# A change to a kernel

A Trainium2 kernel in raw Bass. Each change is traced through the code before it is run; then its result is given, and at the end why.

## The inputs

The reference program's inputs, by name, type and shape:

~~~text
x: float32 [128, 128, 256]
adj: float32 [128, 128, 128]
L0_gnn_W_t: float32 [256, 256]
L0_gnn_b_t: float32 [256]
L0_gnn_W_h: float32 [256, 256]
L0_gnn_theta: float32 [256, 256]
L1_gnn_w_se: float32 [3, 256]
L1_gnn_b_se: float32 [3]
L1_gnn_conv1_w: float32 [256, 256, 1]
L1_gnn_bn1_g: float32 [256]
L1_gnn_bn1_b: float32 [256]
L1_gnn_bn1_m: float32 [256]
L1_gnn_bn1_v: float32 [256]
L1_gnn_conv2_w: float32 [256, 256, 17]
L1_gnn_bn2_g: float32 [256]
L1_gnn_bn2_b: float32 [256]
L1_gnn_bn2_m: float32 [256]
L1_gnn_bn2_v: float32 [256]
L1_gnn_w_msg: float32 [256, 256]
L1_gnn_b_msg: float32 [256]
L1_gnn_w_ih: float32 [768, 512]
L1_gnn_b_ih: float32 [768]
L1_gnn_w_hh: float32 [768, 256]
L1_gnn_b_hh: float32 [768]
~~~

## The kernel

This version passes the check below. Parts that the changes do not touch are left out, as marked.

~~~python
from contextlib import ExitStack
import numpy as np
import concourse.bass as bass
from concourse import mybir
F32 = mybir.dt.float32
F32R = mybir.dt.float32r
ALU = mybir.AluOpType
ACT = mybir.ActivationFunctionType
P = 128
D = 256
KD = D // P
EPS = 1e-5
TAPS = 17
L = P + TAPS // 2
SLOTS = L // 2
REST = (L - P) // 2
CW = 64
CHUNKS = D // CW
def reached(eng, sem, count):
    if isinstance(count, int) and count <= 0:
        return
    eng.wait_ge(sem, count)
def pipeline(eng, units, stages, step, peeled=0, unroll=2):
    first = max(stages, peeled)
    first += -first % unroll
    for i in range(first):
        step(i, i % unroll, i // unroll, lambda s, i=i: 0 <= i - s < units)
    with eng.Fori(first // unroll, units // unroll) as block:
        for u in range(unroll):
# ... lines 30 to 36 stand in the diff
    RING = 4
    PIECES = 4
# ... lines 39 to 49 stand in the diff
        bt_raw = sb("bt_raw", [P, D])
        bt_hr = sb("bt_hr", [P, D], F32R)
        bt_h = sb("bt_h", [P, D])
        bt_l = sb("bt_l", [P, D])
        bt_rows = sb("bt_rows", [P, 2, D], F32R)
        ones0 = sb("ones0", [P, P])
# ... lines 56 to 61 stand in the diff
        xh = sb("xh", [P, 2, KD, 2 * P], F32R)
        xl = sb("xl", [P, 2, KD, 2 * P], F32R)
        ah = sb("ah", [P, 2, 2, P], F32R)
        al = sb("al", [P, 2, 2, P], F32R)
        fh = sb("fh", [P, 2, 2, D], F32R)
        fl = sb("fl", [P, 2, 2, D], F32R)
# ... lines 68 to 80 left out
        neg_half = sb("neg_half", [P, 4])
# ... lines 82 to 85 left out
        dw = sb("dw", [ROWS, GW], F32R)
        tr = sb("tr", [P, TC])
# ... lines 88 to 99 stand in the diff
        s_wl = sem("weights_low")
        s_in = [sem(f"x_adj_loaded{b}") for b in range(RING)]
        s_xn = [sem(f"x_nodes_loaded{b}") for b in range(RING)]
# ... lines 103 to 130 left out
        s_tr = sem("taps_loaded")
        s_th = sem("taps_high")
        s_tl = sem("taps_low")
        s_ts = sem("taps_stored")
# ... lines 135 to 145 stand in the diff
            sp.dma_start(bt_raw[:, :], b_t.partition_broadcast(P)).then_inc(s_w, 16)
            sp.dma_start(mk[:, :], masks).then_inc(s_w, 16)
            sp.dma_start(dw_raw[:, :], dft_w).then_inc(s_w, 16)
# ... lines 149 to 197 stand in the diff
            nc.scalar.activation(w_hi[:, :, :], w_raw[:, :, :], ACT.Copy).then_inc(s_wh, 1)
            nc.scalar.activation(bt_hr[:, :], bt_raw[:, :], ACT.Copy).then_inc(s_wh, 1)
            nc.scalar.activation(dw_hi[:, :], dw_raw[:, :], ACT.Copy).then_inc(s_wh, 1)
            act.wait_ge(s_k, 3)
            nc.scalar.activation(ones[:, :], ones0[:, :], ACT.Copy).then_inc(s_wh, 1)
# ... lines 203 to 208 stand in the diff
                        reached(act, s_hom, p2 - 1)
# ... lines 210 to 223 stand in the diff
                    reached(act, s_ex, p)
                    nc.scalar.activation(below[:, :, :], mix[:, u], ACT.Relu, scale=-1.0).then_inc(s_below, 1)
                    reached(act, s_below, p + 1)
                    reached(act, s_res, p)
                    nc.scalar.activation(ex[:, :, :], below[:, :, :], ACT.Exp, scale=-1.0).then_inc(s_ex, 1)
                if live(1):
                    p = i - 1
                    r = (n - 1) % RING
# ... lines 232 to 239 stand in the diff
                    reached(act, s_hom, p - 1)
# ... lines 241 to 250 stand in the diff
                if live(2):
# ... lines 252 to 259 stand in the diff
                    reached(act, s_out[v], (p - v) * 8)
                    nc.scalar.activation(x1t[:, v], ps_t[:, :, :], ACT.Copy).then_inc(s_x1t, 1)
# ... lines 262 to 270 stand in the diff
            nc.gpsimd.memset(ident[:, :], 0.0).then_inc(s_k, 1)
            nc.gpsimd.memset(neg_half[:, :], -0.5).then_inc(s_k, 1)
            nc.gpsimd.memset(eps[:, :], EPS).then_inc(s_k, 1)
            pool.wait_ge(s_k, 4)
            nc.gpsimd.affine_select(out=ident[:, :], in_=ident[:, :], compare_op=ALU.not_equal, fill=1.0,
                                    base=0, pattern=[[-1, P]], channel_multiplier=1).then_inc(s_k, 1)
# ... lines 277 to 282 stand in the diff
                        reached(pool, s_diff, i - 3)
# ... lines 284 to 294 left out
                if live(4):
# ... lines 296 to 299 left out
                    nc.gpsimd.tensor_tensor(res[:, u], ex[:, :, :], xn[:, n % RING], ALU.add).then_inc(s_res, 1)
                if live(1):
                    p = i - 1
# ... lines 303 to 309 stand in the diff
            dve.wait_ge(s_wh, 3)
            nc.vector.tensor_tensor(w_lo[:, :, :], w_raw[:, :, :], w_hi[:, :, :].bitcast(F32), ALU.subtract).then_inc(s_wl, 1)
            nc.vector.scalar_tensor_tensor(dw[:, :], dw_hi[:, :].bitcast(F32), mk[0:ROWS, 3:4], dw_raw[:, :],
                                           ALU.mult, ALU.add).then_inc(s_wl, 1)
            nc.vector.tensor_tensor(bt_l[:, :], bt_raw[:, :], bt_hr[:, :].bitcast(F32), ALU.subtract).then_inc(s_wl, 1)
            nc.vector.tensor_scalar(bt_h[:, :], bt_hr[:, :].bitcast(F32), mk[:, 0:1], None, ALU.mult).then_inc(s_wl, 1)
            dve.wait_ge(s_wl, 4)
            for b in range(2):
                nc.vector.scalar_tensor_tensor(bt_rows[:, b], bt_l[:, :], mk[:, 1:2], bt_h[:, :], ALU.mult, ALU.add).then_inc(s_wl, 1)
# ... lines 319 to 325 stand in the diff
                    nc.vector.tensor_scalar(sums_eps[:, u, 0:2], ps_deg[:, :, 0], 1e-6, None, ALU.add).then_inc(s_dege, 1)
                if live(5):
                    reached(dve, s_x1, p5 - 1)
                    reached(dve, s_res, p5 + 1)
                    nc.vector.scalar_tensor_tensor(y[:, v], mix[:, v], 0.0, res[:, v], ALU.max, ALU.add).then_inc(s_y, 1)
# ... lines 331 to 368 left out
                if live(2):
                    reached(dve, s_het, p2 + 1)
                    reached(dve, s_hom, p2 - 1)
                    for b in range(2):
# ... lines 373 to 384 stand in the diff
            pe.wait_ge(s_wh, 4)
            pe.wait_ge(s_k, 5)
# ... lines 387 to 398 stand in the diff
                    if b == 0:
                        reached(pe, s_xl, p2 + 1)
                        reached(pe, s_fl, p2 - 1)
                        reached(pe, s_mix, p2 - 1)
                    for t, (xx, ww, c) in enumerate(terms):
                        last = nc.tensor.matmul(ps_hh[:, 2 * u + b, :], xx[:, u, c, b * P:b * P + P], ww[:, c, 0:2 * D],
                                                start=(t == 0), stop=(t == len(terms) - 1))
                    last.then_inc(s_proj, 1)
                if live(2):
                    reached(pe, s_al, p2 + 1)
                    reached(pe, s_x1t, i - 7)
                    for b in range(2):
                        nc.tensor.matmul(ps_deg[:, b], al[:, u, b], ones[:, 0:2], start=True, stop=False)
# ... lines 412 to 419 stand in the diff
                    reached(pe, s_diff, p)
                    for b in range(2):
# ... lines 422 to 433 stand in the diff
                    reached(pe, s_x1t, p)
                    reached(pe, s_dege, p2 + 1 if live(2) else pairs)
                    for b in range(2):
                        for c in range(KD):
                            last = nc.tensor.transpose(ps_t[:, c, b * P:b * P + P], x1[:, v, b, c * P:c * P + P], ident[:, :])
                    last.then_inc(s_xp, 1)
                if live(2):
                    reached(pe, s_gd, p2)
                    nc.tensor.matmul(ps_g.rearrange("p b d -> p (b d)"), ones[:, :], bt_rows.rearrange("p b d -> p (b d)"), start=True, stop=False)
                    for b in range(2):
                        for t, (xx, ww, c) in enumerate(terms):
# ... lines 445 to 485 stand in the diff
        hh = sb("hh", [P, 2, B, D], F32R)
        hl = sb("hl", [P, 2, B, D], F32R)
# ... lines 488 to 500 stand in the diff
        s_c1 = sem("conv1_done")
# ... lines 502 to 505 left out
        s_xs = sem("spectrum_summed")
# ... lines 507 to 529 stand in the diff
                    reached(pool, s_xh, p + 1)
                    reached(pool, s_c1, p - 1)
                    nc.gpsimd.tensor_tensor(xl[:, (u - 1) % 2], x[:, r], xh[:, (u - 1) % 2].bitcast(F32), ALU.subtract).then_inc(s_xl, 1)
# ... lines 533 to 546 stand in the diff
                    for b in range(B):
                        reached(act, s_f, B * p + b + 1)
                        reached(act, s_xs, B * (p - 1) + b + 1)
                        nc.scalar.activation(rest[:, b], ps_f[:, b, :, L:2 * L], ACT.Copy).then_inc(s_fr, 1)
                if live(1):
                    p, r = i - 1, (u - 1) % RING
                    at_block = k if r <= u else k - 1
                    reached(act, s_x[r], (at_block + 1) * 16)
                    reached(act, s_c1, p - 1)
                    nc.scalar.activation(xh[:, (u - 1) % 2], x[:, r], ACT.Copy).then_inc(s_xh, 1)
                if live(2):
                    p, r = i - 2, (u - 2) % RING
                    reached(act, s_c1, p + 1)
                    reached(act, s_f, B * (p - 1))
                    nc.scalar.activation(hh[:, u % 2], ps_c[:, r], ACT.Relu).then_inc(s_hh, 1)
# ... lines 562 to 597 stand in the diff
                                                ps_f[:, b, :, 0:L], rest[:, b], ALU.add).then_inc(s_xs, 1)
                if live(2):
                    p, r = i - 2, (u - 2) % RING
                    reached(dve, s_hh, p + 1)
                    reached(dve, s_f, B * (p - 1))
                    nc.vector.scalar_tensor_tensor(hl[:, u % 2], ps_c[:, r], 0.0, hh[:, u % 2].bitcast(F32), ALU.max, ALU.subtract).then_inc(s_hl, 1)
# ... lines 604 to 620 stand in the diff
                        passes = [q for c in range(KD) for q in ((xl, w_h, c), (xh, w_l, c), (xh, w_h, c))]
                        for t, (xx, ww, c) in enumerate(passes):
                            last = nc.tensor.matmul(ps_c[:, r, b], xx[:, v, c, nodes], ww[:, c], start=False,
                                                    stop=(b == B - 1 and t == len(passes) - 1))
                    last.then_inc(s_c1, 1)
                if live(3):
                    p, v = i - 3, (u - 3) % 2
                    reached(pe, s_hl, p + 1)
                    for b in range(B):
                        reached(pe, s_xs, B * (p - 1) + b + 1)
                        for c in range(KD):
                            nc.tensor.matmul(ps_f[:, b, c, 0:2 * L], hh[:, v, b, c * P:c * P + P], f.rearrange("p s d -> p (s d)"), start=True, stop=False)
# ... lines 633 to 656 stand in the diff
        s_yc = sem("products_copied")
# ... lines 658 to 663 left out
        STAGES = 4
        UNROLL = BUFS * SPLIT
        assert REST == BUFS
        def place(s):
            return x_spec[:, :, bass.ds(s, 1)].rearrange("p c o r g -> p c (o r g)")
        def is_rest(s):
            return isinstance(s, int) and s < REST
# ... lines 671 to 681 stand in the diff
                        reached(sp, s_yl, s + 1)
                        for part, rows in enumerate((yh, yl)):
                            sp.dma_start(y_rest[part, :, 2 * s:2 * s + 2], rows[:, s % 2].bitcast(F32)).then_inc(s_rest[s % 2], 16)
                    else:
                        reached(sp, s_ys, s)
                        sp.dma_start(y_spec[bass.ds(2 * s - 2 * REST, 2)].rearrange("d g c -> g d c"), place(s)).then_inc(s_out, 16)
# ... lines 688 to 745 left out
            def step(i, u, k, live):
                if live(2):
                    s, b, v = i - 2, (u - 2) % BUFS, (u - 2) % SPLIT
                    reached(pe, s_wl, s + 1)
                    if isinstance(s, int) and s == BUFS:
                        pe.wait_ge(s_yc, 1)
                    reached(pe, s_ys, s - BUFS)
                    re, im, both = slice(0, 1), slice(1, 2), slice(0, 2)
                    if isinstance(s, int) and s == 0:
                        three_passes(ps[:, b, 0, re], 0, v, re, True, True)
                        three_passes(ps[:, b, 0, im], 1, v, im, True, True).then_inc(s_m, 1)
                    else:
                        three_passes(ps[:, b, 0], 0, v, both, True, False)
                        three_passes(ps[:, b, 0, im], 1, v, re, False, True)
                        three_passes(ps[:, b, 1, re], 1, v, im, True, True).then_inc(s_m, 1)
            pipeline(pe, SLOTS, STAGES, step, unroll=UNROLL)
def phase_c(nc, G, x1_t, y_spec, y_rest, dft_i, dft_r, bn2, masks, adj_t, w_ih, w_hh, w_ms, b_ih, b_hh, b_msg, b_se, form, y_n):
    B = 4
    T = B * P
# ... lines 765 to 768 left out
    with ExitStack() as ctx:
        def sb(name, shape, dt=F32):
            return ctx.enter_context(nc.sbuf_tensor("c_" + name, shape, dt))
        def sem(name):
            return ctx.enter_context(nc.semaphore("c_" + name))
# ... lines 774 to 790 left out
        ident = sb("ident", [P, P])
        neg_half = sb("neg_half", [P, B])
# ... lines 793 to 798 left out
        bn = sb("bn", [P, 4, KD])
# ... lines 800 to 804 left out
        mk = sb("mk", [P, 5])
        yf = sb("yf", [P, 2, B, D])
        yr = sb("yr", [RR, 2, D], F32R)
        yh = sb("yh", [P, B, D], F32R)
        yl = sb("yl", [P, B, D], F32R)
# ... lines 810 to 825 left out
        aa = sb("aa", [P, B, P])
# ... lines 827 to 830 left out
        tr, rr, hn, npre, nn, tz, xa, nb = (work[:, n] for n in range(8))
# ... lines 832 to 837 left out
        shift = sb("shift", [P, B])
# ... lines 839 to 845 left out
        s_w = sem("message_weights_loaded")
        s_wg = [sem("w_hh_loaded"), sem("w_ih_loaded")]
        s_b = sem("biases_loaded")
        s_wh = sem("weights_high")
        s_wl = sem("weights_low")
        s_c = sem("constants")
# ... lines 852 to 870 left out
        s_ch = sem("xconv_high")
        s_cl = sem("xconv_low")
# ... lines 873 to 893 left out
        s_tr = sem("r_tanh")
# ... lines 895 to 911 left out
        ah, al = ahl[:, :, 0], ahl[:, :, 1]
# ... lines 913 to 957 left out
        def _(act):
# ... lines 959 to 976 left out
            def step(i, u, k, live):
# ... lines 978 to 990 left out
                if live(4):
# ... lines 992 to 994 left out
                    for b in range(B):
                        nc.scalar.activation(yo[:, b], ps_y[:, b], ACT.Identity, bias=shift[:, b:b + 1],
                                             scale=rstd[:, b:b + 1]).then_inc(s_yo, 1)
# ... lines 998 to 1062 left out
            def step(i, u, k, live):
                if live(4):
                    go = i - 4
                    reached(pool, s_ve, go + 1)
                    reached(pool, s_yo, B * go)
                    nc.gpsimd.tensor_tensor(rstd[:, :], var_eps[:, :], neg_half[:, :], ALU.pow).then_inc(s_rstd, 1)
# ... lines 1069 to 1242 left out
        def _(pe):
# ... lines 1244 to 1250 left out
            def gate(bank, v, which, j, own, inputs, sums_of=None, ahead_of_last=None):
                cols = slice(which * D + j * P, which * D + j * P + P)
                out = ps_g[:, bank, :]
                terms = []
# ... lines 1255 to 1365 left out
def masks():
# ... lines 1367 to 1377 left out
def transforms():
    nodes = spectrum(np.arange(P))
    taps = spectrum(TAPS // 2 - np.arange(TAPS))
# ... lines 1381 to 1383 left out
    back = 2.0 / L * spectrum(np.arange(P)).T
# ... lines 1385 to 1390 left out
def kernel(**inputs):
# ... lines 1392 to 1395 left out
    G = x.shape[0]
# ... lines 1397 to 1400 left out
    def bn(layer):
        return vector(np.concatenate([a[f"L1_gnn_bn{layer}_{v}"] for v in "gbmv"]), 4)
    nodes, taps, back, over = transforms()
# ... lines 1404 to 1409 left out
        "w_c1": tiles(a["L1_gnn_conv1_w"][:, :, 0]),
# ... lines 1411 to 1432 left out
    x1_t = nc.dram_tensor("x1_t", (P, KD, G * P), F32, kind="Internal").ap()
    taps_s = nc.dram_tensor("taps_s", (16, 3, 2 * TAPS * 2048), F32, kind="Internal").ap()
    w_spec = nc.dram_tensor("w_spec", (KD * CHUNKS, P, L, CW), F32, kind="Internal").ap()
# ... lines 1436 to 1446 stand in the diff
    return r.results[0]["out_y"].reshape(P, G, D).transpose(1, 0, 2)
~~~

## The check

Each version is built for the chip and then run in the instruction-level simulator with its race detector on. The run must end, and the outputs must be finite and agree with the reference within bounds. A version can fail by a data race, a semaphore race, a deadlock, NaN or inf, wrong values, a read of memory that it has not written, or a refusal by the build. The simulator fills memory that was never written with NaN and refuses most reads of bytes that still belong to an earlier tile.

## Change 1, to the kernel above

~~~diff
--- before.py
+++ after.py
@@ -30,7 +30,18 @@
             step(block * unroll + u, u, block, lambda s: True)
     for i in range(units - units % unroll, units + stages - 1):
         step(i, i % unroll, i // unroll, lambda s, i=i: 0 <= i - s < units)
-def phase_a(nc, G, x_n, x_t, adj_t, w0, b_t, masks, x1_t, taps, taps_s, dft_w, w_spec):
+def written_out(units, stages, step, unroll, lead=0):
+    for i in range(-lead, units + stages - 1):
+        step(i, i % unroll, i // unroll, lambda s, i=i: 0 <= i - s < units)
+def kept(keep):
+    half = KD * D
+    w_h = keep[:, 0:half].rearrange("p (c o) -> p c o", c=KD).bitcast(F32R)
+    w_l = keep[:, half:2 * half].rearrange("p (c o) -> p c o", c=KD).bitcast(F32R)
+    shift_rows = keep[:, 2 * half:3 * half].rearrange("p (b d) -> p b d", b=2).bitcast(F32R)
+    f = keep[:, 3 * half:3 * half + 2 * L].rearrange("p (s l) -> p s l", s=2).bitcast(F32R)
+    ones = keep[:, 3 * half + 2 * L:3 * half + 2 * L + P].bitcast(F32R)
+    return w_h, w_l, shift_rows, f, ones
+def phase_a(nc, G, x_n, x_t, adj_t, w0, b_t, masks, x1_t, taps, taps_s, dft_w, w_spec, w_c1, bn1, dft_f, keep, s_spec):
     pairs = G // 2
     ROWS = 3 * 2 * TAPS
     GW = 2 * L
@@ -39,11 +50,13 @@
     PL = L // PIECES
     TB = 4
     TC = 2 * TAPS * TB * 4 * P // P
+    LEAD = TB
     with ExitStack() as ctx:
         def sb(name, shape, dt=F32):
             return ctx.enter_context(nc.sbuf_tensor("a_" + name, shape, dt))
         def sem(name):
             return ctx.enter_context(nc.semaphore("a_" + name))
+        spec = sb("spec", [P, 2, L, CW])
         w_raw = sb("w_raw", [P, KD, 3 * D])
         w_hi = sb("w_hi", [P, KD, 3 * D], F32R)
         w_lo = sb("w_lo", [P, KD, 3 * D], F32R)
@@ -56,6 +69,20 @@
         ones = sb("ones", [P, P], F32R)
         ident = sb("ident", [P, P])
         mk = sb("mk", [P, 5])
+        c_raw = sb("c_raw", [P, KD, D])
+        c_scaled = sb("c_scaled", [P, KD, D])
+        bn = sb("bn", [P, 4, KD])
+        ve = sb("ve", [P, KD])
+        rs = sb("rs", [P, KD])
+        scale = sb("scale", [P, KD])
+        mscale = sb("mscale", [P, KD])
+        shift = sb("shift", [P, KD])
+        diag = sb("diag", [P, 2, KD, P])
+        shift_h = sb("shift_h", [P, D], F32R)
+        shift_l = sb("shift_l", [P, D])
+        shift_m = sb("shift_m", [P, D])
+        f_raw = sb("f_raw", [P, L])
+        c_h, c_l, shift_rows, f, ones_kept = kept(keep)
         xt = sb("xt", [P, RING, KD, 2 * P])
         at = sb("at", [P, RING, 2, P])
         xn = sb("xn", [P, RING, 2, D])
@@ -88,12 +115,12 @@
         th = sb("th", [P, TC], F32R)
         tl = sb("tl", [P, TC], F32R)
         gs = sb("gs", [ROWS, RING, 4, P], F32R)
-        spec = sb("spec", [P, 2, L, CW])
         ps_hh = ctx.enter_context(nc.psum_tensor("a_ps_hh", [P, 4, 2 * D], F32))
         ps_g = ctx.enter_context(nc.psum_tensor("a_ps_g", [P, 2, D], F32))
         ps_hom = ctx.enter_context(nc.psum_tensor("a_ps_hom", [P, 2, D], F32))
         ps_t = ctx.enter_context(nc.psum_tensor("a_ps_t", [P, KD, 2 * P], F32))
         ps_w = ctx.enter_context(nc.psum_tensor("a_ps_w", [P, 2 * D], F32))
+        ps_scale, ps_shift = ps_w[:, 0:D], ps_w[:, D:2 * D]
         ps_deg = ps_t[:, 0, 0:4].rearrange("p (b two) -> p b two", b=2)
         s_w = sem("weights_loaded")
         s_wh = sem("weights_high")
@@ -135,11 +162,18 @@
         s_gs = [sem(f"taps_stacked{b}") for b in range(RING)]
         s_gm = sem("spectra_made")
         s_gw = sem("spectra_copied")
-        s_spec = [sem("spectra_stored0"), sem("spectra_stored1")]
+        s_cw = sem("spectrum_weights_loaded")
+        s_cn = sem("normalisation_steps")
+        s_rs = sem("normalisation_rsqrt")
+        s_bc = sem("normalisation_on_all_partitions")
+        s_ch = sem("spectrum_weights_high")
+        s_cl = sem("spectrum_weights_low")
         block = ctx.enter_context(nc.Block())
         STAGES = 8
         UNROLL = 16
         assert pairs == KD * (D // 8) and UNROLL * 8 == 2 * CW
+        def taps_live(i):
+            return lambda s: 0 <= i + LEAD - s < pairs
         @block.sync
         def _(sp):
             sp.dma_start(w_raw[:, :, :], w0).then_inc(s_w, 16)
@@ -149,49 +183,55 @@
             def step(i, n, k, live):
                 u = n % 2
                 v = 1 - u
+                t, tn, tk = i + LEAD, (i + LEAD) % UNROLL, (i + LEAD) // UNROLL
+                ahead = taps_live(i)
                 if live(0):
                     r = n % RING
                     reached(sp, s_xl, i - RING + 1)
                     reached(sp, s_al, i - RING + 1)
                     sp.dma_start(xt[:, r], x_t[:, :, bass.ts(i, 2 * P)]).then_inc(s_in[r], 16)
                     sp.dma_start(at[:, r], adj_t[:, bass.ts(i, 2 * P)].rearrange("p (b m) -> p b m", b=2)).then_inc(s_in[r], 16)
-                    if n % TB == 0:
-                        m = k * (UNROLL // TB) + n // TB
-                        here = taps[bass.ds(m, 1)]
-                        reached(sp, s_tl, m)
-                        sp.dma_start(tr[:, :], here.rearrange("o p c -> (o p) c")).then_inc(s_tr, 16)
+                if ahead(0) and tn % TB == 0:
+                    m = t // TB
+                    here = taps[bass.ds(m, 1)]
+                    reached(sp, s_tl, m)
+                    sp.dma_start(tr[:, :], here.rearrange("o p c -> (o p) c")).then_inc(s_tr, 16)
                 if live(4):
                     p = i - 4
                     reached(sp, s_res, p - RING + 1)
                     sp.dma_start(xn[:, n % RING], x_n[:, bass.ts(p, 2 * D)].rearrange("p (b d) -> p b d", b=2)).then_inc(s_xn[n % RING], 16)
-                    if n % TB == 0:
-                        m = k * (UNROLL // TB) + n // TB - 1
-                        here = taps_s[bass.ds(m, 1)]
-                        reached(sp, s_tl, m + 1)
-                        for copy, part in enumerate((th, tl, th)):
-                            sp.dma_start(here[:, copy].rearrange("o (p c) -> (o p) c", p=P), part[:, :].bitcast(F32)).then_inc(s_ts, 16)
-                if live(6):
-                    q, r = i - 6, (n - 6) % RING
-                    m, at_step = k * (UNROLL // TB) + (n - 6) // TB, (n - 6) % TB
+                if ahead(4) and tn % TB == 0:
+                    m = t // TB - 1
                     here = taps_s[bass.ds(m, 1)]
+                    reached(sp, s_tl, m + 1)
+                    for copy, part in enumerate((th, tl, th)):
+                        sp.dma_start(here[:, copy].rearrange("o (p c) -> (o p) c", p=P), part[:, :].bitcast(F32)).then_inc(s_ts, 16)
+                if ahead(6):
+                    q, r = t - 6, (t - 6) % RING
+                    m, at_step = (t - 6) // TB, (t - 6) % TB
+                    here = taps_s[bass.ds(m, 1)]
+                    reached(sp, s_gm, 4 * (q - RING + 1))
                     reached(sp, s_ts, 48 * (m + 1))
                     sp.dma_start(gs[:, r].rearrange("p c k -> p (c k)").bitcast(F32),
                                  here.rearrange("o h (r x c) -> (o h r) x c", x=TB, c=4 * P)[:, at_step]).then_inc(s_gs[r], 16)
-                piece = n % 8 - 1
-                if 0 <= piece < PIECES and live(10 + piece):
-                    q = i - 10 - piece
-                    half = (n - 10 - piece) % 16 // 8
+                piece = tn % 8 - 1
+                if 0 <= piece < PIECES and ahead(10 + piece):
+                    q = t - 10 - piece
+                    half = q % 16 // 8
                     reached(sp, s_gw, 4 * (q + 1))
-                    sp.dma_start(w_spec[bass.ds(2 * k - 2 + half, 1), :, piece * PL:piece * PL + PL].rearrange("o p d c -> (o p) d c"),
+                    sp.dma_start(w_spec[bass.ds(2 * tk - 2 + half, 1), :, piece * PL:piece * PL + PL].rearrange("o p d c -> (o p) d c"),
                                  spec[:, half, piece * PL:piece * PL + PL]).then_inc(s_spec[half], 16)
+                if i == pairs - 8:
+                    sp.dma_start(bn[:, :, :], bn1).then_inc(s_cw, 16)
+                    sp.dma_start(c_raw[:, :, :], w_c1).then_inc(s_cw, 16)
+                    sp.dma_start(f_raw[:, :], dft_f).then_inc(s_cw, 16)
                 if live(9):
                     p = i - 9
                     reached(sp, s_x1t, p + 1)
                     sp.dma_start(x1_t[:, :, bass.ts(p, 2 * P)], x1t[:, v]).then_inc(s_out[v], 16)
-            pipeline(sp, pairs, 10 + PIECES, step, unroll=UNROLL)
+            written_out(pairs, 10 + PIECES, step, UNROLL, LEAD)
             for u in range(2):
                 sp.wait_ge(s_out[u], 16 * (pairs // 2))
-                sp.wait_ge(s_spec[u], 16 * PIECES * (KD * CHUNKS // 2))
         @block.scalar
         def _(act):
             act.wait_ge(s_w, 64)
@@ -203,6 +243,8 @@
             def step(i, n, k, live):
                 u = n % 2
                 v = 1 - u
+                t, tn, tk = i + LEAD, (i + LEAD) % UNROLL, (i + LEAD) // UNROLL
+                ahead = taps_live(i)
                 p2 = i - 2
                 def f_high(b):
                     if b == 0:
@@ -210,14 +252,24 @@
                         reached(act, s_root, p2 + 1)
                     reached(act, s_proj, 2 * p2 + b + 1)
                     nc.scalar.activation(fh[:, u, b], ps_hh[:, 2 * u + b, 0:D], ACT.Copy, scale=roots[:, u, b:b + 1])
-                def spectra_out(q, c, back):
-                    at_step = (n - back) % 16
+                def spectra_out(q, c):
+                    at_step = q % 16
                     half, first = at_step // 8, at_step % 8 * 8 + 2 * c
                     if first == 0:
-                        reached(act, s_spec[half], k * 16 * PIECES)
+                        reached(act, s_spec[half], q // 16 * 16 * PIECES)
                     reached(act, s_gm, 4 * q + c + 1)
                     nc.scalar.activation(spec[:, half, :, first:first + 2], ps_w[:, 0:GW].rearrange("p (d j) -> p d j", j=2),
                                          ACT.Copy).then_inc(s_gw, 1)
+                if i == pairs - 2:
+                    act.wait_ge(s_cw, 48)
+                    nc.scalar.activation(f[:, 0], f_raw[:, :], ACT.Copy).then_inc(s_ch, 1)
+                    nc.scalar.activation(ones_kept, ones0[:, :], ACT.Copy)
+                if i == pairs + 4:
+                    act.wait_ge(s_bc, 1)
+                    nc.scalar.activation(shift_h[:, :], ps_shift, ACT.Copy).then_inc(s_ch, 1)
+                if i == pairs + 5:
+                    act.wait_ge(s_cn, 9)
+                    nc.scalar.activation(c_h, c_scaled[:, :, :], ACT.Copy).then_inc(s_ch, 1)
                 if live(4):
                     p = i - 4
                     reached(act, s_mix, p + 1)
@@ -232,8 +284,8 @@
                     reached(act, s_in[r], (k * (UNROLL // RING) + (n - 1) // RING + 1) * (16 * 2))
                     reached(act, s_gp, p - 1)
                     nc.scalar.activation(xh[:, v], xt[:, r], ACT.Copy).then_inc(s_xh, 1)
-                if live(7):
-                    spectra_out(i - 7, 3, 7)
+                if ahead(7):
+                    spectra_out(t - 7, 3)
                 if live(1):
                     p = i - 1
                     r = (n - 1) % RING
@@ -241,10 +293,10 @@
                     nc.scalar.activation(ah[:, v], at[:, r], ACT.Copy).then_inc(s_ah, 1)
                 if live(2):
                     f_high(0)
-                if live(6):
-                    spectra_out(i - 6, 0, 6)
-                if live(1) and n % TB == 1:
-                    m = k * (UNROLL // TB) + n // TB
+                if ahead(6):
+                    spectra_out(t - 6, 0)
+                if ahead(1) and tn % TB == 1:
+                    m = t // TB
                     reached(act, s_tr, 16 * (m + 1))
                     reached(act, s_ts, 48 * m)
                     nc.scalar.activation(th[:, :], tr[:, :], ACT.Copy).then_inc(s_th, 1)
@@ -252,8 +304,8 @@
                     f_high(1)
                     reached(act, s_mix, p2 - 1)
                     nc.scalar.activation(het[:, u], ps_hh[:, 2 * u:2 * u + 2, D:2 * D], ACT.Copy).then_inc(s_het, 1)
-                if live(6):
-                    spectra_out(i - 6, 1, 6)
+                if ahead(6):
+                    spectra_out(t - 6, 1)
                 if live(7):
                     p = i - 7
                     reached(act, s_xp, p + 1)
@@ -262,9 +314,9 @@
                 if live(2):
                     reached(act, s_gp, p2 + 1)
                     nc.scalar.activation(ps_g[:, :, :], ps_g[:, :, :], ACT.Tanh, scale=0.5).then_inc(s_gate, 1)
-                if live(6):
-                    spectra_out(i - 6, 2, 6)
-            pipeline(act, pairs, STAGES, step, unroll=UNROLL)
+                if ahead(6):
+                    spectra_out(t - 6, 2)
+            written_out(pairs, STAGES, step, UNROLL, LEAD)
         @block.gpsimd
         def _(pool):
             nc.gpsimd.memset(ones0[:, :], 1.0).then_inc(s_k, 1)
@@ -277,6 +329,9 @@
             def step(i, n, k, live):
                 u = n % 2
                 v = 1 - u
+                if i == pairs - 2:
+                    pool.wait_ge(s_cn, 1)
+                    nc.gpsimd.tensor_tensor(rs[:, :], ve[:, :], neg_half[:, 0:KD], ALU.pow).then_inc(s_rs, 1)
                 if live(2) or live(6):
                     if live(2):
                         reached(pool, s_dege, i - 1)
@@ -303,7 +358,7 @@
                     reached(pool, s_ah, p + 1)
                     reached(pool, s_hom, p - 1)
                     nc.gpsimd.tensor_tensor(al[:, v], at[:, (n - 1) % RING], ah[:, v].bitcast(F32), ALU.subtract).then_inc(s_al, 1)
-            pipeline(pool, pairs, STAGES, step, unroll=UNROLL)
+            written_out(pairs, STAGES, step, UNROLL, LEAD)
         @block.vector
         def _(dve):
             dve.wait_ge(s_k, 4)
@@ -319,7 +374,40 @@
             def step(i, n, k, live):
                 u = n % 2
                 v = 1 - u
+                t, tn, tk = i + LEAD, (i + LEAD) % UNROLL, (i + LEAD) // UNROLL
+                ahead = taps_live(i)
                 p2, p3, p5, p6 = i - 2, i - 3, i - 5, i - 6
+                if i == pairs - 3:
+                    dve.wait_ge(s_cw, 48)
+                    nc.vector.tensor_scalar(ve[:, :], bn[:, 3], EPS, None, ALU.add).then_inc(s_cn, 1)
+                if i == pairs:
+                    dve.wait_ge(s_rs, 1)
+                    nc.vector.tensor_tensor(scale[:, :], bn[:, 0], rs[:, :], ALU.mult).then_inc(s_cn, 1)
+                    dve.wait_ge(s_cn, 2)
+                    nc.vector.tensor_tensor(mscale[:, :], bn[:, 2], scale[:, :], ALU.mult).then_inc(s_cn, 1)
+                    for c in range(KD):
+                        nc.vector.tensor_scalar(diag[:, 0, c], ident[:, :], scale[:, c:c + 1], None, ALU.mult).then_inc(s_cn, 1)
+                    dve.wait_ge(s_cn, 3)
+                    nc.vector.tensor_tensor(shift[:, :], bn[:, 1], mscale[:, :], ALU.subtract).then_inc(s_cn, 1)
+                    dve.wait_ge(s_cn, 6)
+                    for c in range(KD):
+                        last = nc.vector.tensor_scalar(diag[:, 1, c], ident[:, :], shift[:, c:c + 1], None, ALU.mult)
+                    last.then_inc(s_cn, 1)
+                    dve.wait_ge(s_ch, 1)
+                    nc.vector.tensor_tensor(f[:, 1], f_raw[:, :], f[:, 0].bitcast(F32), ALU.subtract).then_inc(s_cl, 1)
+                if i == pairs + 4:
+                    dve.wait_ge(s_ch, 2)
+                    nc.vector.tensor_tensor(shift_l[:, :], ps_shift, shift_h[:, :].bitcast(F32), ALU.subtract).then_inc(s_cn, 1)
+                    for c in range(KD):
+                        last = nc.vector.tensor_tensor(c_scaled[:, c], c_raw[:, c], ps_scale, ALU.mult)
+                    last.then_inc(s_cn, 1)
+                    nc.vector.tensor_scalar(shift_m[:, :], shift_h[:, :].bitcast(F32), mk[:, 0:1], None, ALU.mult).then_inc(s_cn, 1)
+                if i == pairs + 5:
+                    dve.wait_ge(s_cn, 10)
+                    for b in range(2):
+                        nc.vector.scalar_tensor_tensor(shift_rows[:, b], shift_l[:, :], mk[:, 1:2], shift_m[:, :], ALU.mult, ALU.add).then_inc(s_cl, 1)
+                    dve.wait_ge(s_ch, 3)
+                    nc.vector.tensor_tensor(c_l, c_scaled[:, :, :], c_h.bitcast(F32), ALU.subtract).then_inc(s_cl, 1)
                 if live(2):
                     reached(dve, s_deg, p2 + 1)
                     reached(dve, s_root, p2 - 1)
@@ -373,12 +461,12 @@
                         last = nc.vector.scalar_tensor_tensor(fl[:, u, b], ps_hh[:, 2 * u + b, 0:D], roots[:, u, b:b + 1],
                                                               fh[:, u, b].bitcast(F32), ALU.mult, ALU.subtract)
                     last.then_inc(s_fl, 1)
-                if live(1) and n % TB == 1:
-                    m = k * (UNROLL // TB) + n // TB
+                if ahead(1) and tn % TB == 1:
+                    m = t // TB
                     reached(dve, s_th, m + 1)
                     reached(dve, s_ts, 48 * m)
                     nc.vector.tensor_tensor(tl[:, :], tr[:, :], th[:, :].bitcast(F32), ALU.subtract).then_inc(s_tl, 1)
-            pipeline(dve, pairs, STAGES, step, unroll=UNROLL)
+            written_out(pairs, STAGES, step, UNROLL, LEAD)
         @block.tensor
         def _(pe):
             pe.wait_ge(s_wl, 6)
@@ -387,12 +475,14 @@
             def step(i, n, k, live):
                 u = n % 2
                 v = 1 - u
+                t, tn, tk = i + LEAD, (i + LEAD) % UNROLL, (i + LEAD) // UNROLL
+                ahead = taps_live(i)
                 p2 = i - 2
                 terms = [(xx, ww, c) for c in range(KD) for xx, ww in ((xl, w_hi), (xh, w_lo), (xh, w_hi))]
-                def spectra(q, c, back):
-                    r = (n - back) % RING
+                def spectra(q, c):
+                    r = q % RING
                     if c == 0:
-                        reached(pe, s_gs[r], 16 * (k * (UNROLL // RING) + (n - back) // RING + 1))
+                        reached(pe, s_gs[r], 16 * (q // RING + 1))
                     reached(pe, s_gw, 4 * q + c)
                     nc.tensor.matmul(ps_w[:, 0:GW], gs[:, r, c], dw[:, :], start=True, stop=True).then_inc(s_gm, 1)
                 def project(b):
@@ -412,8 +502,8 @@
                         last = nc.tensor.matmul(ps_deg[:, b], ah[:, u, b], ones[:, 0:2], start=False, stop=True)
                     last.then_inc(s_deg, 1)
                     project(0)
-                if live(7):
-                    spectra(i - 7, 3, 7)
+                if ahead(7):
+                    spectra(t - 7, 3)
                 if live(3):
                     p = i - 3
                     reached(pe, s_fl, p + 1)
@@ -422,12 +512,12 @@
                         for t, (aa, ff) in enumerate(((al, fh), (ah, fl), (ah, fh))):
                             last = nc.tensor.matmul(ps_hom[:, b], aa[:, v, b], ff[:, v, b], start=(t == 0), stop=(t == 2))
                     last.then_inc(s_hom, 1)
-                if live(6):
-                    spectra(i - 6, 0, 6)
+                if ahead(6):
+                    spectra(t - 6, 0)
                 if live(2):
                     project(1)
-                if live(6):
-                    spectra(i - 6, 1, 6)
+                if ahead(6):
+                    spectra(t - 6, 1)
                 if live(7):
                     p = i - 7
                     reached(pe, s_x1, p + 1)
@@ -445,41 +535,31 @@
                             last = nc.tensor.matmul(ps_g[:, b], xx[:, u, c, b * P:b * P + P], ww[:, c, 2 * D:3 * D],
                                                     start=False, stop=(b == 1 and t == len(terms) - 1))
                     last.then_inc(s_gp, 1)
-                if live(6):
-                    spectra(i - 6, 2, 6)
-            pipeline(pe, pairs, STAGES, step, unroll=UNROLL)
-def phase_spectrum(nc, G, x1_t, w_c1, bn1, masks, dft_f, x_spec):
+                if ahead(6):
+                    spectra(t - 6, 2)
+                if i == pairs + 3:
+                    pe.wait_ge(s_gw, 4 * pairs)
+                    pe.wait_ge(s_cn, 7)
+                    nc.tensor.matmul(ps_scale, ones0[:, :], diag[:, 0].rearrange("p c n -> p (c n)"), start=True, stop=True)
+                    nc.tensor.matmul(ps_shift, ones0[:, :], diag[:, 1].rearrange("p c n -> p (c n)"), start=True, stop=True).then_inc(s_bc, 1)
+            written_out(pairs, STAGES, step, UNROLL, LEAD)
+PAIRS = 3
+def load_filters(sp, w, w_spec, s_w, buffer, slot):
+    sp.dma_start(w[:, buffer].rearrange("p t q s r c -> p (t q) (s r c)"),
+                 w_spec.rearrange("n p d c -> p n d c")[:, :, bass.ds(2 * slot, 4)].rearrange("p n d c -> p n (d c)")
+                 ).then_inc(s_w[buffer], 16)
+def phase_spectrum(nc, G, x1_t, keep, x_spec, s_spec, w, w_spec, s_w):
     B = 2
     T = B * P
     units = G // B
     RING = 4
+    stored = 4 * KD * CHUNKS // 2
     with ExitStack() as ctx:
         def sb(name, shape, dt=F32):
             return ctx.enter_context(nc.sbuf_tensor("s_" + name, shape, dt))
         def sem(name):
             return ctx.enter_context(nc.semaphore("s_" + name))
-        w_raw = sb("w_raw", [P, KD, D])
-        w_scaled = sb("w_scaled", [P, KD, D])
-        w_h = sb("w_h", [P, KD, D], F32R)
-        w_l = sb("w_l", [P, KD, D], F32R)
-        bn = sb("bn", [P, 4, KD])
-        ve = sb("ve", [P, KD])
-        neg_half = sb("neg_half", [P, KD])
-        rs = sb("rs", [P, KD])
-        scale = sb("scale", [P, KD])
-        mscale = sb("mscale", [P, KD])
-        shift = sb("shift", [P, KD])
-        ident = sb("ident", [P, P])
-        diag = sb("diag", [P, 2, KD, P])
-        shift_h = sb("shift_h", [P, D], F32R)
-        shift_l = sb("shift_l", [P, D])
-        shift_m = sb("shift_m", [P, D])
-        shift_rows = sb("shift_rows", [P, B, D], F32R)
-        ones0 = sb("ones0", [P, P])
-        ones = sb("ones", [P, P], F32R)
-        mk = sb("mk", [P, 5])
-        f_raw = sb("f_raw", [P, L])
-        f = sb("f", [P, 2, L], F32R)
+        w_h, w_l, shift_rows, f, ones = kept(keep)
         x = sb("x", [P, RING, KD, T])
         xh = sb("xh", [P, 2, KD, T], F32R)
         xl = sb("xl", [P, 2, KD, T], F32R)
@@ -488,13 +568,6 @@
         rest = sb("rest", [P, B, KD, L])
         ps_c = ctx.enter_context(nc.psum_tensor("s_ps_c", [P, RING, B, D], F32))
         ps_f = ctx.enter_context(nc.psum_tensor("s_ps_f", [P, B, KD, 2 * D], F32))
-        ps_scale, ps_shift = ps_f[:, 0, 0, 0:D], ps_f[:, 0, 1, 0:D]
-        s_w = sem("constants_loaded")
-        s_on = sem("ones_set")
-        s_c = sem("normalisation_steps")
-        s_rs = sem("normalisation_rsqrt_then_rows")
-        s_wh = sem("weights_high")
-        s_wl = sem("weights_low")
         s_x = [sem(f"x1_loaded{b}") for b in range(RING)]
         s_xh = sem("x1_high")
         s_xl = sem("x1_low")
@@ -507,23 +580,17 @@
         block = ctx.enter_context(nc.Block())
         @block.sync
         def _(sp):
-            for dst, src in ((bn[:, :, :], bn1), (w_raw[:, :, :], w_c1), (mk[:, :], masks), (f_raw[:, :], dft_f)):
-                sp.dma_start(dst, src).then_inc(s_w, 16)
             def step(i, u, k, live):
                 if live(0):
                     reached(sp, s_xl, i - RING + 1)
                     sp.dma_start(x[:, u], x1_t[:, :, bass.ts(i, T)]).then_inc(s_x[u], 16)
             pipeline(sp, units, 5, step, unroll=RING)
+            for u in range(2):
+                sp.wait_ge(s_spec[u], 16 * stored)
+            for pair in range(PAIRS):
+                load_filters(sp, w, w_spec, s_w, pair, 2 * pair)
         @block.gpsimd
         def _(pool):
-            nc.gpsimd.memset(ones0[:, :], 1.0).then_inc(s_on, 1)
-            nc.gpsimd.memset(neg_half[:, :], -0.5).then_inc(s_on, 1)
-            nc.gpsimd.memset(ident[:, :], 0.0).then_inc(s_on, 1)
-            pool.wait_ge(s_on, 3)
-            nc.gpsimd.affine_select(out=ident[:, :], in_=ident[:, :], compare_op=ALU.not_equal, fill=1.0,
-                                    base=0, pattern=[[-1, P]], channel_multiplier=1).then_inc(s_on, 1)
-            pool.wait_ge(s_c, 1)
-            nc.gpsimd.tensor_tensor(rs[:, :], ve[:, :], neg_half[:, :], ALU.pow).then_inc(s_rs, 1)
             def step(i, u, k, live):
                 if live(1):
                     p, r = i - 1, (u - 1) % RING
@@ -533,14 +600,6 @@
             pipeline(pool, units, 5, step, unroll=RING)
         @block.scalar
         def _(act):
-            act.wait_ge(s_w, 64)
-            nc.scalar.activation(f[:, 0], f_raw[:, :], ACT.Copy).then_inc(s_wh, 1)
-            act.wait_ge(s_on, 3)
-            nc.scalar.activation(ones[:, :], ones0[:, :], ACT.Copy).then_inc(s_wh, 1)
-            act.wait_ge(s_rs, 2)
-            nc.scalar.activation(shift_h[:, :], ps_shift, ACT.Copy).then_inc(s_wh, 1)
-            act.wait_ge(s_c, 9)
-            nc.scalar.activation(w_h[:, :, :], w_scaled[:, :, :], ACT.Copy).then_inc(s_wh, 1)
             def step(i, u, k, live):
                 if live(4):
                     p = i - 4
@@ -562,36 +621,12 @@
             pipeline(act, units, 5, step, unroll=RING)
         @block.vector
         def _(dve):
-            dve.wait_ge(s_w, 64)
-            nc.vector.tensor_scalar(ve[:, :], bn[:, 3], EPS, None, ALU.add).then_inc(s_c, 1)
-            dve.wait_ge(s_rs, 1)
-            nc.vector.tensor_tensor(scale[:, :], bn[:, 0], rs[:, :], ALU.mult).then_inc(s_c, 1)
-            dve.wait_ge(s_c, 2)
-            nc.vector.tensor_tensor(mscale[:, :], bn[:, 2], scale[:, :], ALU.mult).then_inc(s_c, 1)
-            dve.wait_ge(s_on, 4)
-            for c in range(KD):
-                nc.vector.tensor_scalar(diag[:, 0, c], ident[:, :], scale[:, c:c + 1], None, ALU.mult).then_inc(s_c, 1)
-            dve.wait_ge(s_c, 3)
-            nc.vector.tensor_tensor(shift[:, :], bn[:, 1], mscale[:, :], ALU.subtract).then_inc(s_c, 1)
-            dve.wait_ge(s_c, 6)
-            for c in range(KD):
-                last = nc.vector.tensor_scalar(diag[:, 1, c], ident[:, :], shift[:, c:c + 1], None, ALU.mult)
-            last.then_inc(s_c, 1)
-            dve.wait_ge(s_wh, 3)
-            nc.vector.tensor_tensor(f[:, 1], f_raw[:, :], f[:, 0].bitcast(F32), ALU.subtract).then_inc(s_wl, 1)
-            nc.vector.tensor_tensor(shift_l[:, :], ps_shift, shift_h[:, :].bitcast(F32), ALU.subtract).then_inc(s_c, 1)
-            for c in range(KD):
-                last = nc.vector.tensor_tensor(w_scaled[:, c], w_raw[:, c], ps_scale, ALU.mult)
-            last.then_inc(s_c, 1)
-            nc.vector.tensor_scalar(shift_m[:, :], shift_h[:, :].bitcast(F32), mk[:, 0:1], None, ALU.mult).then_inc(s_c, 1)
-            dve.wait_ge(s_c, 10)
-            for b in range(B):
-                nc.vector.scalar_tensor_tensor(shift_rows[:, b], shift_l[:, :], mk[:, 1:2], shift_m[:, :], ALU.mult, ALU.add).then_inc(s_wl, 1)
-            dve.wait_ge(s_wh, 4)
-            nc.vector.tensor_tensor(w_l[:, :, :], w_scaled[:, :, :], w_h[:, :, :].bitcast(F32), ALU.subtract).then_inc(s_wl, 1)
             def step(i, u, k, live):
                 if live(4):
                     p = i - 4
+                    if isinstance(i, int) and i == 4:
+                        for half in range(2):
+                            dve.wait_ge(s_spec[half], 16 * stored)
                     for b in range(B):
                         reached(dve, s_fr, B * p + b + 1)
                         nc.vector.tensor_tensor(x_spec.rearrange("p c s r g -> p g c (s r)")[:, bass.ds(B * p + b, 1)].rearrange("p o c d -> p (o c) d"),
@@ -604,17 +639,12 @@
             pipeline(dve, units, 5, step, unroll=RING)
         @block.tensor
         def _(pe):
-            pe.wait_ge(s_on, 4)
-            pe.wait_ge(s_c, 7)
-            nc.tensor.matmul(ps_scale, ones0[:, :], diag[:, 0].rearrange("p c n -> p (c n)"), start=True, stop=True)
-            nc.tensor.matmul(ps_shift, ones0[:, :], diag[:, 1].rearrange("p c n -> p (c n)"), start=True, stop=True).then_inc(s_rs, 1)
-            pe.wait_ge(s_wl, 4)
             def step(i, u, k, live):
                 if live(2):
                     p, r, v = i - 2, (u - 2) % RING, u % 2
                     reached(pe, s_xl, p + 1)
                     reached(pe, s_hl, p - RING + 1)
-                    nc.tensor.matmul(ps_c[:, r].rearrange("p b d -> p (b d)"), ones[:, :],
+                    nc.tensor.matmul(ps_c[:, r].rearrange("p b d -> p (b d)"), ones,
                                      shift_rows.rearrange("p b d -> p (b d)"), start=True, stop=False)
                     for b in range(B):
                         nodes = slice(b * P, b * P + P)
@@ -633,24 +663,20 @@
                             last = nc.tensor.matmul(ps_f[:, b, c, 0:L], hl[:, v, b, c * P:c * P + P], f[:, 0], start=False, stop=True)
                         last.then_inc(s_f, 1)
             pipeline(pe, units, 5, step, unroll=RING)
-def phase_product(nc, G, x_spec, w_spec, y_spec, y_rest):
+def phase_product(nc, G, x_spec, w, w_spec, y_spec, y_rest, keep, s_w):
     BUFS = 4
     SPLIT = 3
-    PAIRS = 3
     with ExitStack() as ctx:
         def sb(name, shape, dt=F32):
             return ctx.enter_context(nc.sbuf_tensor("m_" + name, shape, dt))
         def sem(name):
             return ctx.enter_context(nc.semaphore("m_" + name))
-        w = sb("w", [P, PAIRS, KD, CHUNKS, 2, 2, CW])
         wh = sb("wh", [P, SPLIT, KD, CHUNKS, 2, CW], F32R)
         wl = sb("wl", [P, SPLIT, KD, CHUNKS, 2, CW], F32R)
         xh = sb("xh", [P, SPLIT, KD, 2, G], F32R)
         xl = sb("xl", [P, SPLIT, KD, 2, G], F32R)
-        yh = sb("yh", [P, 2, 2, D], F32R)
-        yl = sb("yl", [P, 2, 2, D], F32R)
+        yh, yl = (keep[:, n * 4 * D:(n + 1) * 4 * D].rearrange("p (b r d) -> p b r d", b=2, r=2).bitcast(F32R) for n in range(2))
         ps = ctx.enter_context(nc.psum_tensor("m_ps", [P, BUFS, 2, 2, D], F32))
-        s_w = [sem(f"filters_loaded{b}") for b in range(PAIRS)]
         s_hi = sem("x_then_filters_high")
         s_wl = sem("filters_low")
         s_m = sem("products_done")
@@ -671,11 +697,9 @@
         @block.sync
         def _(sp):
             def step(i, u, k, live):
-                if u % 2 == 0 and live(0):
+                if u % 2 == 0 and live(0) and not (isinstance(i, int) and i < 2 * PAIRS):
                     reached(sp, s_wl, i - 2 * PAIRS + 2)
-                    sp.dma_start(w[:, u // 2 % PAIRS].rearrange("p t q s r c -> p (t q) (s r c)"),
-                                 w_spec.rearrange("n p d c -> p n d c")[:, :, bass.ds(2 * i, 4)].rearrange("p n d c -> p n (d c)")
-                                 ).then_inc(s_w[u // 2 % PAIRS], 16)
+                    load_filters(sp, w, w_spec, s_w, u // 2 % PAIRS, i)
                 if live(7):
                     s = i - 7
                     if is_rest(s):
@@ -1436,11 +1460,16 @@
     y_spec = nc.dram_tensor("y_spec", (P, G, D), F32, kind="Internal").ap()
     y_rest = nc.dram_tensor("y_rest", (2, G, 2 * REST, D), F32, kind="Internal").ap()
     y_n = nc.dram_tensor("out_y", (P, G * D), F32, kind="ExternalOutput").ap()
-    phase_a(nc, G, d["x_n"], d["x_t"], d["adj_t"], d["w0"], d["b_t"], d["masks"], x1_t, d["taps"], taps_s, d["dft_w"], w_spec)
     with ExitStack() as ctx:
+        keep = ctx.enter_context(nc.sbuf_tensor("keep", [P, 8 * D], F32))
+        s_spec = [ctx.enter_context(nc.semaphore(f"spectra_stored{half}")) for half in range(2)]
+        s_w = [ctx.enter_context(nc.semaphore(f"filters_loaded{b}")) for b in range(PAIRS)]
+        phase_a(nc, G, d["x_n"], d["x_t"], d["adj_t"], d["w0"], d["b_t"], d["masks"], x1_t, d["taps"], taps_s, d["dft_w"], w_spec,
+                d["w_c1"], d["bn1"], d["dft_f"], keep, s_spec)
         x_spec = ctx.enter_context(nc.sbuf_tensor("x_spec", [P, KD, SLOTS, 2, G], F32))
-        phase_spectrum(nc, G, x1_t, d["w_c1"], d["bn1"], d["masks"], d["dft_f"], x_spec)
-        phase_product(nc, G, x_spec, w_spec, y_spec, y_rest)
+        w = ctx.enter_context(nc.sbuf_tensor("m_w", [P, PAIRS, KD, CHUNKS, 2, 2, CW], F32))
+        phase_spectrum(nc, G, x1_t, keep, x_spec, s_spec, w, w_spec, s_w)
+        phase_product(nc, G, x_spec, w, w_spec, y_spec, y_rest, keep, s_w)
     phase_c(nc, G, x1_t, y_spec, y_rest, d["dft_i"], d["dft_r"], d["bn2"], d["masks"], d["adj_t"], d["w_ih"], d["w_hh"], d["w_ms"],
             d["b_ih"], d["b_hh"], d["b_msg"], d["b_se"], d["form"], y_n)
     r = run_bass_kernel_spmd(nc, [arrays], core_ids=[0])
~~~

### Trace

1. The diff, in order.
- `written_out` unrolls all steps from `-lead`. `kept` cuts `keep` into `w_h, w_l, shift_rows, f, ones`.
- `phase_a` gains normalisation buffers, `LEAD = TB = 4`, an earlier `spec`, and `ps_scale, ps_shift` in `ps_w`.
- Semaphores: `s_spec` becomes an argument, and `s_cw, s_cn, s_rs, s_bc, s_ch, s_cl` are new.
- SP: taps, `gs` and `w_spec` transfers move to `t = i + LEAD`. A wait on `s_gm` is added, and the final `s_spec` waits are removed.
- ACT: `spectra_out(q, c)` uses `t`, and the constant copies are added.
- Pool and DVE: the normalisation steps arrive, and the tap split uses `t`.
- PE: `spectra(q, c)` uses `t`, and the broadcast matmuls are added.
- `phase_spectrum`: setup removed, `s_spec` waits and filter preloads added.
- `phase_product`: `w` and `s_w` are passed in, `yh, yl` lie in `keep`, and the first three loads are skipped.
- `kernel`: allocates `keep`, `s_spec`, `s_w`, `w`.

2. `kept`: D=256 and KD=2 give half=512; L=128+8=136. The extents are 0:512, 512:1024, 1024:1536, 1536:1808 and 1808:1936. `keep` has 2048 words, so all fit. `yh, yl` take 0:1024 and 1024:2048, which is exact.

3. Space in the product phase, in bytes per partition:
- `keep` 8192; `x_spec` 2*68*2*128*4 = 139264; `w` 3*2*4*2*2*64*4 = 24576.
- `wh, wl` 12288 each; `xh, xl` 6144 each.
- Sum: 208896. The Trainium skill's SBUF page gives 224 KiB less 16 KiB of descriptor scratch, or 212992. It fits by about 4,000. The sum for `phase_a` cannot be formed, as lines are left out.

4. Range of i. The assert gives pairs = 2*32 = 64. The loops run from i=-4. For negative i every `live` is false, and `n = i % 16` is non-negative. `ahead(6)` is first true at t=6, i=2, and last true at t=69, i=65.

5. SP, first trips. At i=-4, t=0, it loads `tr` for m=0. At i=0, t=4, it waits `s_tl` >= 1 and stores three parts to `taps_s` (48). At i=2, t=6, q=0, it waits `s_ts` >= 48 and loads `gs[0]`. `gs[1]` comes at i=3, `gs[2]` at i=4 and `gs[3]` at i=5. The reuse guard `reached(sp, s_gm, 4 * (q - RING + 1))` demands 4 at q=4. SP has no inner loop over the name `t`, so its q is right.

6. ACT in the printed lines: `spectra_out(t - 6, 0)` and its siblings use t=i+4, and nothing printed rebinds `t`. At i=2, q=0, it waits for `s_gm` 1, 2, 3 with c=0, 1, 2, and at i=3 for 4 with c=3. Its q and the intended schedule agree.

7. PE: does `t` survive the step? It is bound at the top as `t, tn, tk = i + LEAD, ...`. `project` holds `for t, (xx, ww, c) in enumerate(terms)`, but that is a nested function, so its `t` is its own. The block `if live(3):` is different: `for t, (aa, ff) in enumerate(((al, fh), (ah, fl), (ah, fh))):` stands in `step` itself and leaves t=2. The gate block of the third `live(2)` likewise has `for t, (xx, ww, c) in enumerate(terms)` in `step`, with six terms, and leaves t=5. `spectra` calls follow both loops.

8. PE at i=2, by hand. t=6, `ahead(7)` is false and `live(3)` is false. `spectra(0, 0)` waits `s_gs[0]` >= 16 and writes `ps_w[:, 0:GW]`. `project(1)` leaves `t` alone. `spectra(0, 1)` waits `s_gw` >= 1. `live(7)` is false. The gate loop then sets t=5. `ahead(6)` closes over i, not `t`, so it is still true, and the call is `spectra(-1, 2)`. Inside, r = -1 % 4 = 3, c != 0 skips the `s_gs` wait, and `reached(pe, s_gw, 4*-1 + 2)` has count -2, so `if isinstance(count, int) and count <= 0: return` drops it. The matmul reads `gs[:, 3, 2]` and writes `ps_w` at once.

9. Is that write ordered with ACT by something else? ACT reads c=1 out of `ps_w[:, 0:GW]` on `s_gm` >= 2 and increments `s_gw` to 2. PE should wait for that 2. Between `spectra(0, 1)` and this matmul the printed PE waits are only `reached(pe, s_gd, p2)` with p2=0, which returns. Nothing orders ACT's read before PE's write: it is an unsynchronised PSUM access to one bank. The PSUM page says that TensorE writing where another engine reads the same bank and quadrant raises a collision, with no arbitration by the hardware.

10. The SBUF operand: `gs[:, 3]` is written by SP's DMA at i=5, counted on `s_gs[3]`. PE reads it at i=2 with no wait on that semaphore. SP gates its i=5 load on `s_gm` >= 4*(3-4+1) = 0, so that side does not order it either. This is a second race with a DMA, or a read of unwritten bytes if the DMA has not landed; timing decides.

11. PE at i=3: t=7, and `spectra(0, 3)` precedes the `live(3)` loop, so it is right. Then t=2 gives `spectra(-4, 0)`: r=0, the `s_gs` count is 16*(-1+1)=0 and the `s_gw` count is -16, both dropped. It should have used `gs[1]` and waited `s_gw` >= 4. A middle trip, i=30, is the same: q should be 28 but is -4. At i=65 `live(3)` (62 < 64) still holds, so the fault runs to the end.

12. Deadlock? Each call still does `.then_inc(s_gm, 1)`, so ACT and SP counts are met; no hang follows from this. Values would be wrong too, as most filters come from `gs[0]` or `gs[3]`.

13. Remaining places. The broadcast matmuls at i=67 follow `pe.wait_ge(s_gw, 256)` and `s_cn` >= 7. `s_cn` runs 1, 2, 3, 4-5, 6, 7, then 8, 9, 10, matching its waits. The removed `s_spec` waits return in SP and DVE of `phase_spectrum` with 16*16 = 256 per half (4 pieces x 4 chunks), in DVE before `x_spec` is written over the bytes of `spec` and in SP before the filter loads. These close.

14. Weighing. The reused name `t` on PE drops the `s_gw` and `s_gs` waits from i=2 on, on every schedule. The missing order on `ps_w` against ACT and on `gs` against the DMA is independent of timing. An unwritten read or NaN from `gs[3]` at the same matmul is possible, and wrong values lie behind both. The forecast is a data race reported first.

Verdict before the run: it fails with a data race (chance of passing: 3 in 100).

### Result

The version read memory that it had not written, or went out of bounds.

~~~text
RuntimeError: Attempt to read data for sbuf tensor a_gs (id: 64) accessed memory that's uninitialized
~~~

## Trying a fix

Steps 7, 8 and 10 found it. The message's uninitialized read of a_gs fits the read of gs[:, 3, 2] in step 10, issued before any load of that slot. The repair must give spectra a pair number that no loop rebinds, at all four PE calls.

~~~diff
--- before.py
+++ after.py
@@ -504,5 +504,5 @@
                     project(0)
                 if ahead(7):
-                    spectra(t - 7, 3)
+                    spectra(i + LEAD - 7, 3)
                 if live(3):
                     p = i - 3
@@ -514,9 +514,9 @@
                     last.then_inc(s_hom, 1)
                 if ahead(6):
-                    spectra(t - 6, 0)
+                    spectra(i + LEAD - 6, 0)
                 if live(2):
                     project(1)
                 if ahead(6):
-                    spectra(t - 6, 1)
+                    spectra(i + LEAD - 6, 1)
                 if live(7):
                     p = i - 7
@@ -537,5 +537,5 @@
                     last.then_inc(s_gp, 1)
                 if ahead(6):
-                    spectra(t - 6, 2)
+                    spectra(i + LEAD - 6, 2)
                 if i == pairs + 3:
                     pe.wait_ge(s_gw, 4 * pairs)
~~~

At i=2 all three calls now carry q=0, and at i=3 the last carries q=0 and the next q=1. The waits on s_gs and s_gw therefore match SP's loads and ACT's copies, and the products reach s_gm in order. No increment or space changes. The risk is a second fault hidden so far: a rebound t in left-out DVE lines, or the normalisation tail, whose counts add up in the printed lines. A pass is likely. Chance of passing: 82 in 100.

The patched version passed the check.

The pass confirms that the rebound `t` on PE was the fault and that no second one stood behind it in this check; it was not run on a chip. The patch cures it. It writes no new wait and leaves every increment alone, but the counts that PE passes to `reached` do change: the `s_gs` and `s_gw` waits that were dropped for counts of 0 or less are emitted again. The call with c=3 came before the loops and was already right, so its edit is only for consistency. The DVE risk in the forecast was a guess at left-out lines, and no run showed it.

## Why change 1 failed

A Python loop rebinds its name for the rest of the enclosing function, while `ahead` closes over i and keeps saying that the call is live. In the kernel before the change the calls were `spectra(i - 6, 0, 6)` and the slot came from `n`, so a clobbered `t` was harmless.

By the code a chip would be harmed too: `gs` slots 0 and 3 repeated or stale give wrong filters, and the dropped `s_gw` waits expose the `ps_w` collision that the PSUM page describes.

The trace in hindsight. Step 14 went wrong: "The forecast is a data race reported first". Step 10 saw that `gs[:, 3]` might be unwritten, but left it at "timing decides", and step 14 ranked it behind the `ps_w` race without weighing which of the two the same instruction meets first.

The printed code pointed towards the read. PE reaches the bad matmul in its step 2, while SP's load of slot 3 comes in its step 5, after a wait at i=4 for `s_tl` >= 2 and, at i=5, for `s_xl` and `s_al` >= 2. Step 10 named only the `s_gm` count of 0 and omitted those. They do not prove that the load is late, but they make it likely.

The `ps_w` race of step 9 follows from the printed waits, though the message does not show it. The patched version has neither, since its q is 0 there and its wait is `s_gw` >= 2.

To carry over. When a step function gains a variable that later calls use, look for loops in the same Python scope that rebind it, and compute the index and wait counts after each loop. If one instruction then both reads an unloaded slot and races on its output, weigh how late the slot's load comes before naming the race.
